# A change to a kernel

A Trainium2 kernel in raw Bass. Each change is traced through the code before it is run; then its result is given, and at the end why.

## The inputs

From the reference program:

~~~python
kernel_name = 'mk_macaron_d1_jaxref_r4_5df440'
~~~

The reference program's inputs, by name, type and shape:

~~~text
L0_attn_x: float32 [1, 4096, 256]
L0_attn_wq: float32 [256, 256]
L0_attn_bq: float32 [256]
L0_attn_wk: float32 [256, 256]
L0_attn_bk: float32 [256]
L0_attn_wv: float32 [256, 256]
L0_attn_bv: float32 [256]
L0_attn_wo: float32 [256, 256]
L0_attn_bo: float32 [256]
L0_ffn_wqkv: float32 [2, 256, 1536]
L0_ffn_q_scale: float32 [2, 64]
L0_ffn_k_scale: float32 [2, 64]
L0_ffn_wo: float32 [2, 512, 256]
L0_ffn_ln_g: float32 [2, 256]
L0_ffn_ln_b: float32 [2, 256]
L0_ffn_w1: float32 [2, 256, 1364]
L0_ffn_b1: float32 [2, 1364]
L0_ffn_w2: float32 [2, 682, 256]
L0_ffn_b2: float32 [2, 256]
~~~

## The kernel

This version passes the check below. Parts that the changes do not touch are left out, as marked.

~~~python
from collections import namedtuple
from contextlib import ExitStack
import numpy as np
import concourse.bass as bass
from concourse import mybir
F32 = mybir.dt.float32
BF16 = mybir.dt.bfloat16
ALU = mybir.AluOpType
ACT = mybir.ActivationFunctionType
AX = mybir.AxisListType
P = 128
D = 256
KC = D // P
S = 4096
NT = S // P
DEPTH = 2
WH = 8
WD = 64
INNER = WH * WD
HID = int(D * 4 * 2 / 3)
NC = -(-HID // P)
NH = 16
HD = D // NH
GT = 4
NG = NT // GT
# ... lines 26 to 32 stand in the diff
    return Tile(2 * p + slot, 2 * (p + before) + slot, slot, p + before)
def exists(pair, odd, ahead):
    return not isinstance(pair, int) or 0 <= 2 * pair + odd + ahead < NT
def pass_gate(eng, sem, semaphore, value):
    eng.wait_ge(semaphore, value)
    eng.sem_inc(sem.gates_passed, 1)
def stepped(eng, step, first, last):
    for s in range(first, 2):
        step(s // 2, s % 2)
    with eng.Fori(1, NT // 2 - 1) as pair:
        for odd in range(2):
            step(pair, odd)
    for s in range(NT - 2, last + 1):
        step(s // 2, s % 2)
def window_attention(nc, m, sem, before):
    with ExitStack() as ctx:
        def sb(name, shape, dt=F32):
            return ctx.enter_context(nc.sbuf_tensor(name + m.tag, shape, dt))
        def ps(name, shape, dt=F32):
            return ctx.enter_context(nc.psum_tensor(name + m.tag, shape, dt))
        X, h = m.X, sb("h", [P, 2, D])
        hT = sb("hT", [P, 2, KC, P])
        rope_raw = sb("rope_raw", [P, 2, 4, WD])
        rope = sb("rope", [P, 2, 4, WD])
        squares = sb("squares", [P, 2, INNER])
        ssq = sb("ssq", [P, 2, 2 * WH])
        rnorm = sb("rnorm", [P, 2, 2 * WH])
# ... lines 60 to 66 stand in the diff
        smax = sb("smax", [P, 2, WH])
        nbias = sb("nbias", [P, 2, WH])
        probs = sb("probs", [P, 2, WH, 2 * P])
# ... lines 70 to 84 stand in the diff
            nc.sync.dma_start(m.wqkv[:], m.wqkv_dram[m.layer]).then_inc(sem.w_attn_in, 16)
            nc.sync.dma_start(m.scales[:], m.scales_dram[m.layer].partition_broadcast(P)).then_inc(sem.w_attn_in, 16)
            nc.sync.dma_start(m.wo[:], m.wo_dram[m.layer]).then_inc(sem.w_attn_in, 16)
            def load(pair, odd):
                a = tile_at(pair, before, odd)
                if exists(pair, odd, -2):
                    sp.wait_ge(sem.hT_made, a.count - 1)
                    sp.wait_ge(sem.rope_made, a.count - 1)
                nc.sync.dma_start(h[:, a.slot, 0:P], X[:, a.place, 0:P]).then_inc(sem.h_in[a.slot], 16)
                nc.sync.dma_start(h[1:P, a.slot, P:D], X[0:P - 1, a.place, P:D]).then_inc(sem.h_in[a.slot], 16)
                last = m.zeros[0:1, 0:P] if not exists(pair, odd, -1) else X[P - 1:P, a.place - 1, P:D]
                nc.sync.dma_start(h[0:1, a.slot, P:D], last).then_inc(sem.h_in[a.slot], 16)
                nc.sync.dma_start(rope_raw[:, a.slot], m.rope_dram[a.place]).then_inc(sem.rope_in[a.slot], 16)
            for s in range(2):
                load(s // 2, s % 2)
            with sp.Fori(1, NT // 2) as pair:
                for odd in range(2):
                    load(pair, odd)
            for dst, src in m.mlp_weights(m.layer):
                nc.sync.dma_start(dst, src).then_inc(sem.w_mlp_in, 16)
        @block.tensor
        def _(pe):
            def step(pair, odd):
                cur, nxt, nxt2, prv = (tile_at(pair, before, odd, k) for k in (0, 1, 2, -1))
                is_cur, is_nxt, is_nxt2, is_prv = (exists(pair, odd, k) for k in (0, 1, 2, -1))
                is_prv2 = exists(pair, odd, -2)
                if is_cur:
                    pe.wait_ge(sem.qk_rotated, cur.count + 1)
                    for c, slot in ((0, QT), (1, KT)):
                        if is_prv:
                            pe.wait_ge(sem.masked, WH * prv.count + 4 + 2 * c)
                        for j in range(WH // 2):
                            mm = nc.tensor.transpose(ring[:, slot, j * P:(j + 1) * P], qk[:, c, j * P:(j + 1) * P], m.ident[:])
                        mm.then_inc(sem.qkT_made, 1)
                if is_nxt2:
                    pe.wait_ge(sem.h_in[nxt2.slot], 48 * nxt2.turn + 48)
                    if is_prv:
                        pe.wait_ge(sem.masked, WH * prv.count + 8)
                    elif is_nxt:
                        pe.wait_ge(sem.hT_copied, nxt.count + 1)
                    for c in range(KC):
# ... lines 126 to 188 stand in the diff
                    for c in range(KC):
# ... lines 190 to 200 stand in the diff
            def step(pair, odd):
                cur, nxt, nxt2, prv = (tile_at(pair, before, odd, k) for k in (0, 1, 2, -1))
# ... lines 203 to 230 stand in the diff
        @block.vector
        def _(dve):
            def step(pair, odd):
                cur, nxt, nxt2, prv = (tile_at(pair, before, odd, k) for k in (0, 1, 2, -1))
# ... lines 235 to 272 stand in the diff
                    H = WD // 2
                    nc.vector.tensor_tensor(cr[:, :, :, 0:H], raw[:, :, :, H:WD],
# ... lines 275 to 284 stand in the diff
            def scale_tables(pair, odd, ahead):
                a = tile_at(pair, before, odd, ahead)
                pool.wait_ge(sem.rope_in[a.slot], 16 * a.turn + 16)
                if exists(pair, odd, ahead - 2):
# ... lines 289 to 316 stand in the diff
        def sb(name, shape, dt=F32):
            return ctx.enter_context(nc.sbuf_tensor(name + m.tag, shape, dt))
        def ps(name, shape, dt=F32):
            return ctx.enter_context(nc.psum_tensor(name + m.tag, shape, dt))
        X, h = m.X, sb("mh", [P, GT, D])
        stats = sb("stats", [P, GT, nc.vector.BN_STATS_DIM])
        mv = sb("mv", [P, GT, 2])
        shifted_var = sb("shifted_var", [P, GT])
        rstd = sb("rstd", [P, GT])
        hn = sb("hn", [P, GT, D])
        hT = sb("mhT", [P, KC, GW])
        gate = sb("gate", [P, 2, GW])
        u = sb("u", [P, NC, GW])
        xb = sb("xb", [P, GT, D])
        turn_ps = ps("turn_ps", [P, 2, 4, P])
        ag_ps = ps("ag_ps", [P, 2, 2, GW])
        y_ps = ps("y_ps", [P, 2, 512])
        block = ctx.enter_context(nc.Block())
        def groups(eng, body):
            with eng.Fori(0, NG - 1) as g:
                body(g, before + g, True)
            body(NG - 1, before + NG - 1, False)
        @block.sync
        def _(sp):
            def load(g, count, first):
                if not first:
                    sp.wait_ge(sem.ln_applied, GT * count)
                nc.sync.dma_start(h[:, :, 0:P], X[:, bass.ds(g * GT, GT), 0:P]).then_inc(sem.mh_in, 16)
                nc.sync.dma_start(h[1:P, :, P:D], X[0:P - 1, bass.ds(g * GT, GT), P:D]).then_inc(sem.mh_in, 16)
                before_group = m.zeros[0:1, 0:P] if first else X[P - 1:P, g * GT - 1, P:D]
                nc.sync.dma_start(h[0:1, 0, P:D], before_group).then_inc(sem.mh_in, 16)
                nc.sync.dma_start(h[0:1, 1:GT, P:D], X[P - 1:P, bass.ds(g * GT, GT - 1), P:D]).then_inc(sem.mh_in, 16)
            load(0, before, True)
            with sp.Fori(1, NG) as g:
                load(g, before + g, False)
        @block.tensor
        def _(pe):
            def turn(count):
                for t in range(GT):
# ... lines 356 to 358 left out
                    for c in range(KC):
                        mm = nc.tensor.transpose(turn_ps[:, t % 2, c], hn[:, t, c * P:(c + 1) * P], m.ident[:])
                    mm.then_inc(sem.mhT_made, 1)
            pe.wait_ge(sem.w_mlp_in, m.w_mlp_count(before))
            turn(before)
            def body(g, count, more):
                pe.wait_ge(sem.mhT_copied, GT * count + GT)
                for c, w in enumerate(widths):
                    if c >= 2:
                        pe.wait_ge(sem.u_made, NC * count + c - 1)
                    for half in range(2):
                        for k in range(KC):
                            mm = nc.tensor.matmul(ag_ps[0:w, c % 2, half], m.w1[:, k, half * HID + c * P:half * HID + c * P + w],
                                                  hT[:, k], start=(k == 0), stop=(k == KC - 1))
# ... lines 373 to 375 left out
                for t in range(GT):
# ... lines 377 to 380 left out
                    for c, w in enumerate(widths):
# ... lines 382 to 386 left out
        def _(act):
            act.wait_ge(sem.w_mlp_in, m.w_mlp_count(before))
            def body(g, count, more):
                for c, w in enumerate(widths):
# ... lines 391 to 396 left out
        def _(dve):
            def layernorm(count):
# ... lines 399 to 401 left out
                for t in range(GT):
                    pass_gate(dve, sem, sem.stats_made, GT * count + t + 1)
                    nc.vector.bn_aggr(mv[:, t], stats[:, t]).then_inc(sem.mv_made, 1)
                dve.wait_ge(sem.rstd_made, count + 1)
                for t in range(GT):
                    nc.vector.tensor_scalar(hn[:, t], h[:, t], mv[:, t, 0:1], rstd[:, t:t + 1], ALU.subtract, ALU.mult).then_inc(sem.ln_applied, 1)
            def hidden(c, w, count):
                dve.wait_ge(sem.gelu_made, NC * count + c + 1)
                nc.vector.scalar_tensor_tensor(out=u[0:w, c], in0=ag_ps[0:w, c % 2, 0], scalar=m.b1[0:w, 0, c:c + 1],
                                               in1=gate[0:w, c % 2], op0=ALU.add, op1=ALU.mult).then_inc(sem.u_made, 1)
            def copy_turned(t, count):
                dve.wait_ge(sem.mhT_made, GT * count + t + 1)
                for k in range(KC):
                    mm = nc.vector.tensor_scalar(hT[:, k, t * P:(t + 1) * P], turn_ps[:, t % 2, k],
                                                 m.ln[:, 0, k:k + 1], m.ln[:, 1, k:k + 1], ALU.mult, ALU.add)
                mm.then_inc(sem.mhT_copied, 1)
            dve.wait_ge(sem.w_mlp_in, m.w_mlp_count(before))
            layernorm(before)
            for t in range(GT):
                copy_turned(t, before)
            def body(g, count, more):
                for c, w in enumerate(widths):
                    if c == 2 and more:
                        layernorm(count + 1)
                    if c == 0 and not isinstance(count, int) or c == 0 and count > before:
# ... lines 427 to 431 left out
                for t in range(GT):
# ... lines 433 to 435 left out
                    nc.vector.tensor_tensor(X[:, g * GT + t], xb[:, t], y_ps[:, t % 2, 0:D], ALU.add).then_inc(sem.mx_added, 1)
            groups(dve, body)
        @block.gpsimd
        def _(pool):
            def rstds(count):
                pass_gate(pool, sem, sem.mv_made, GT * count + GT)
                nc.gpsimd.tensor_scalar(shifted_var[:], mv[:, :, 1], EPS, None, ALU.add).then_inc(sem.eps_added, 1)
                pool.wait_ge(sem.eps_added, count + 1)
                nc.gpsimd.tensor_tensor(rstd[:], shifted_var[:], m.minus_half[:, 0:GT], ALU.pow).then_inc(sem.rstd_made, 1)
            pool.wait_ge(sem.w_mlp_in, m.w_mlp_count(before))
            rstds(before)
            def body(g, count, more):
                if not isinstance(count, int) or count > before:
                    pool.wait_ge(sem.mx_added, GT * count)
                nc.gpsimd.tensor_tensor(xb[:], X[:, bass.ds(g * GT, GT)], m.b2[:].unsqueeze(1).broadcast_to([P, GT, D]), ALU.add).then_inc(sem.xb_made, 1)
# ... lines 451 to 455 left out
def rejoin(nc, m, sem, base, scale, store, normalise):
    X = m.X
    with ExitStack() as ctx:
        def sb(name, shape, dt=F32):
            return ctx.enter_context(nc.sbuf_tensor(name + m.tag, shape, dt))
# ... lines 461 to 467 left out
        joined, stats_made, mv_made, eps_added, rstd_made = (
            ctx.enter_context(nc.semaphore(n + m.tag)) for n in ("joined", "jstats_made", "jmv_made", "jeps", "jrstd_made"))
# ... lines 470 to 473 left out
        def _(sp):
            for q in range(NQ if base is not None else 0):
                if scale is None:
                    nc.sync.dma_start(X[:, q * CT:(q + 1) * CT], chunk(base, q)).then_inc(base_in[q], 16)
# ... lines 478 to 482 left out
        def _(act):
            if store is not None:
                for q in range(NQ):
                    act.wait_ge(joined, q + 1)
                    nc.scalar.dma_start(chunk(store, q), X[:, q * CT:(q + 1) * CT]).then_inc(stored[q], 16)
# ... lines 488 to 490 left out
        def _(dve):
            if scale is not None:
                for q in range(NQ):
                    dve.wait_ge(base_in[q], 16)
                    x = X[:, q * CT:(q + 1) * CT].rearrange("p t d -> p (t d)")
                    nc.vector.scalar_tensor_tensor(out=x, in0=x, scalar=scale, in1=part[:, q % 2].rearrange("p t d -> p (t d)"),
                                                   op0=ALU.mult, op1=ALU.add).then_inc(joined, 1)
            if normalise:
                for q in range(NQ):
# ... lines 500 to 505 left out
                    for t in range(CT):
                        nc.vector.bn_stats(stats[:, t], X[:, q * CT + t]).then_inc(stats_made, 1)
# ... lines 508 to 515 left out
        def _(pool):
            if normalise:
                for q in range(NQ):
                    pool.wait_ge(mv_made, CT * (q + 1))
                    nc.gpsimd.tensor_scalar(shifted_var[:], mv[:, :, 1], EPS, None, ALU.add).then_inc(eps_added, 1)
                    pool.wait_ge(eps_added, q + 1)
                    nc.gpsimd.tensor_tensor(rstd[:], shifted_var[:], m.minus_half[:, 0:CT], ALU.pow).then_inc(rstd_made, 1)
def project_heads(nc, m, sem):
    X = m.X
    with ExitStack() as ctx:
        def sb(name, shape, dt=F32):
            return ctx.enter_context(nc.sbuf_tensor(name, shape, dt))
        def ps(name, shape, dt=F32):
            return ctx.enter_context(nc.psum_tensor(name, shape, dt))
# ... lines 530 to 538 left out
        tab = sb("c_tab", [P, 2, 2, 2, HD])
# ... lines 540 to 553 left out
        def _(sp):
            nc.sync.dma_start(w[:], m.cwqkv_dram).then_inc(w_in, 16)
            nc.sync.dma_start(bias[:], m.cbias_dram.partition_broadcast(P)).then_inc(w_in, 16)
            def load(pair, odd):
# ... lines 558 to 562 left out
                nc.sync.dma_start(x[:, a.slot], X[:, a.place]).then_inc(tile_in[a.slot], 16)
                nc.sync.dma_start(tab[:, a.slot], m.crope_dram[a.place]).then_inc(tile_in[a.slot], 16)
# ... lines 565 to 580 left out
        def _(pe):
            def step(pair, odd):
# ... lines 583 to 615 left out
        def _(act):
            def step(pair, odd):
                if exists(pair, odd, 1):
                    a = tile_at(pair, 0, odd, 1)
                    act.wait_ge(xT_made, a.count + 1)
                    nc.scalar.copy(xT[:, a.slot], xT_ps[:, 0:D].rearrange("p (c t) -> p c t", t=P)).then_inc(xT_copied, 1)
                if exists(pair, odd, -1):
# ... lines 623 to 626 left out
                    nc.scalar.copy(parts[:, a.slot, :, 0], rot[:, a.slot]).then_inc(high_made, 1)
                    act.wait_ge(rest_made, a.count + 1)
                    nc.scalar.copy(parts[:, a.slot, :, 1], rest[:, a.slot]).then_inc(mid_made, 1)
                if exists(pair, odd, -2):
# ... lines 631 to 633 left out
                    for qk in range(2):
                        act.wait_ge(partsT_made, 2 * a.count + 1 + qk)
                        nc.scalar.copy(partsT[:, a.slot, 6 * qk:6 * qk + 6], partsT_ps[:, qk, 0:6]).then_inc(partsT_copied, 1)
            stepped(act, step, -1, NT + 1)
        @block.vector
        def _(dve):
            dve.wait_ge(w_in, 32)
            def step(pair, odd):
                if exists(pair, odd, 0):
# ... lines 643 to 646 left out
                    nc.vector.tensor_tensor(qkb[:, a.slot].rearrange("p c n -> p (c n)"), qk_ps[:], bias[:, 0:2 * D], ALU.add).then_inc(qk_biased, 1)
                    pass_gate(dve, sem, v_summed, a.count + 1)
                    nc.vector.tensor_tensor(m.V[:, a.place, :, 0:HD], v_ps[:, 0:D].rearrange("p (h d) -> p h d", d=HD),
                                            bias[:, 2 * D:3 * D].rearrange("p (h d) -> p h d", d=HD), ALU.add).then_inc(v_biased, 1)
# ... lines 651 to 654 left out
                    nc.vector.tensor_tensor(turned[:, a.slot].rearrange("p c (h d) -> p c h d", d=HD),
                                            qkb[:, a.slot].rearrange("p c (h d) -> p c h d", d=HD),
                                            tab[:, a.slot, :, 0].unsqueeze(2).broadcast_to([P, 2, NH, HD]), ALU.mult).then_inc(turned_made, 1)
# ... lines 658 to 665 left out
        def _(pool):
            nc.gpsimd.memset(m.V[:, :, :, HD:HD + 1], 1.0)
            def step(pair, odd):
# ... lines 669 to 687 left out
                nc.gpsimd.tensor_tensor(rot[:, a.slot], turned[:, a.slot], crossed[:, a.slot], ALU.add).then_inc(rot_made, 1)
# ... lines 689 to 718 left out
def causal_attention(nc, m, sem):
    with ExitStack() as ctx:
        def sb(name, shape, dt=F32):
            return ctx.enter_context(nc.sbuf_tensor(name, shape, dt))
        def ps(name, shape, dt=F32):
            return ctx.enter_context(nc.psum_tensor(name, shape, dt))
# ... lines 725 to 730 left out
        probs = sb("d_probs", [P, 4, 2, GW])
# ... lines 732 to 741 left out
        o_ps = ps("d_o", [P, 2, 512])
# ... lines 743 to 772 left out
        def _(pe):
            def chunk(h, b, i, slot):
# ... lines 775 to 778 left out
                last = c == t // GT
# ... lines 780 to 800 left out
            def scores(h, b, n):
# ... lines 802 to 837 left out
            def body(h, b, more):
                for quad in range(NQUAD):
# ... lines 840 to 843 left out
                    for j in range(2):
                        if quad + 1 < NQUAD:
                            scores(h, b, 2 * quad + 2 + j)
                        elif more:
                            scores(h + 1, 1 - b, j)
# ... lines 849 to 854 left out
        def _(act):
            act.sem_inc(exp_made, FREE_ST)
            act.sem_inc(o_read, FREE_O)
            def copy_sums(h, g):
                quad = (g + 1) * (g + 2) // 2 - 1
                act.wait_ge(pv_done, FREE_PROBS + len(PAIRS) * h + 2 * quad + 2)
                nc.scalar.copy(sums[:, g % 2], o_ps[:, g % 2]).then_inc(o_read, 1)
            def body(h, b, more):
                for n, (g, j0) in enumerate(PAIRS):
# ... lines 864 to 866 left out
                    nc.scalar.activation(probs[:, n % 4, :, col:GW], st[:, n % 2, :, col:GW], ACT.Exp).then_inc(exp_made, 1)
# ... lines 868 to 872 left out
        def _(dve):
            def split_maxima(h):
                nc.vector.tensor_reduce(neg_max[:], chunk_max[:], AX.X, ALU.max, negate=True).then_inc(max_made, 1)
# ... lines 876 to 883 left out
            def item(h, b, which, more):
                n, slot = item_count(h, which, more), item_slot(h, b, which, more)
                kind, i = which
                if kind == "chunk":
# ... lines 888 to 890 left out
                    nc.vector.tensor_reduce(chunk_max[:, t, c:c + 1], s_ps[:, slot, 0:w], AX.X, ALU.max).then_inc(s_read, 1)
# ... lines 892 to 901 left out
                else:
                    pass_gate(dve, sem, s_made, n + 1)
                    nc.vector.tensor_reduce(m.O[:, GT * i:GT * (i + 1), h],
                                            s_ps[:, slot].rearrange("p (t c d) -> p t d c", t=GT, c=4)[:, :, 0:HD + 1],
                                            AX.X, ALU.add).then_inc(s_read, 1)
# ... lines 907 to 917 left out
        def _(pool):
# ... lines 919 to 921 left out
            def body(h, b, more):
                if more:
                    pass_gate(pool, sem, pv_done, FREE_PROBS + len(PAIRS) * h)
                    nc.gpsimd.tensor_copy(vh[:, 1 - b, :, 0:HD + 1], m.V[:, :, h + 1]).then_inc(v_in, 1)
            heads(pool, body)
def project_out(nc, m, sem):
    X = m.X
    with ExitStack() as ctx:
        def sb(name, shape, dt=F32):
            return ctx.enter_context(nc.sbuf_tensor(name, shape, dt))
        def ps(name, shape, dt=F32):
            return ctx.enter_context(nc.psum_tensor(name, shape, dt))
        names = "e_w_in recip_made o_made oT_made oT_copied y_made base_made joined".split()
        w_in, recip_made, o_made, oT_made, oT_copied, y_made, base_made, joined = (ctx.enter_context(nc.semaphore("e_" + n)) for n in names)
# ... lines 936 to 940 left out
        oT = sb("e_oT", [P, 2, KC, P])
# ... lines 942 to 944 left out
        oT_ps = ps("e_oT_ps", [P, 2, 512])
        y_ps = ps("e_y_ps", [P, 2, 512])
        block = ctx.enter_context(nc.Block())
        @block.sync
        def _(sp):
            nc.sync.dma_start(w[:], m.cwo_dram).then_inc(w_in, 16)
            nc.sync.dma_start(bias[:], m.cbo_dram.partition_broadcast(P)).then_inc(w_in, 16)
            def load(pair, odd):
                a = tile_at(pair, 0, odd)
                if exists(pair, odd, -2):
                    sp.wait_ge(base_made, a.count - 1)
                nc.sync.dma_start(mid[:, a.slot], m.mid_dram[bass.ts(a.place, P)]).then_inc(mid_in[a.slot], 16)
# ... lines 957 to 962 left out
        def _(pe):
            def step(pair, odd):
                if exists(pair, odd, 0):
                    a = tile_at(pair, 0, odd)
                    pe.wait_ge(o_made, a.count + 1)
                    if exists(pair, odd, -2):
                        pe.wait_ge(oT_copied, a.count - 1)
                    for c in range(KC):
                        mm = nc.tensor.transpose(oT_ps[:, a.slot, c * P:(c + 1) * P], o[:, a.slot, c * P:(c + 1) * P], m.ident[:])
                    mm.then_inc(oT_made, 1)
                if exists(pair, odd, -1):
                    a = tile_at(pair, 0, odd, -1)
                    pe.wait_ge(oT_copied, a.count + 1)
# ... lines 976 to 979 left out
                    for c in range(KC):
                        mm = nc.tensor.matmul(y_ps[:, a.slot, 0:D], oT[:, a.slot, c], w[:, c], start=(c == 0), stop=(c == KC - 1))
                    mm.then_inc(y_made, 1)
            stepped(pe, step, 0, NT)
        @block.scalar
        def _(act):
            def step(pair, odd):
                if exists(pair, odd, 0):
                    a = tile_at(pair, 0, odd)
                    act.wait_ge(oT_made, a.count + 1)
                    if exists(pair, odd, -2):
                        act.wait_ge(y_made, a.count - 1)
                    nc.scalar.copy(oT[:, a.slot], oT_ps[:, a.slot, 0:D].rearrange("p (c t) -> p c t", t=P)).then_inc(oT_copied, 1)
                if exists(pair, odd, -1):
                    a = tile_at(pair, 0, odd, -1)
                    act.wait_ge(joined, a.count + 1)
                    nc.scalar.dma_start(m.late_dram[bass.ts(a.place, P)], late[:, a.slot]).then_inc(late_out[a.slot], 16)
            stepped(act, step, 0, NT)
# ... lines 998 to 1000 left out
        def _(dve):
            def step(pair, odd):
                if exists(pair, odd, 0):
                    a = tile_at(pair, 0, odd)
                    nc.vector.reciprocal(recip[:, a.slot], m.O[:, a.place, :, HD]).then_inc(recip_made, 1)
                    pass_gate(dve, sem, recip_made, a.count + 1)
                    if exists(pair, odd, -2):
                        pass_gate(dve, sem, oT_made, a.count - 1)
                    nc.vector.tensor_tensor(o[:, a.slot].rearrange("p (h d) -> p h d", d=HD), m.O[:, a.place, :, 0:HD],
                                            recip[:, a.slot].unsqueeze(2).broadcast_to([P, NH, HD]), ALU.mult).then_inc(o_made, 1)
                if exists(pair, odd, -1):
                    a = tile_at(pair, 0, odd, -1)
                    dve.wait_ge(base_made, a.count + 1)
                    if exists(pair, odd, -3):
                        dve.wait_ge(late_out[a.slot], 16 * a.turn)
                    dve.wait_ge(y_made, a.count + 1)
                    nc.vector.tensor_tensor(late[:, a.slot], base[:, a.slot], y_ps[:, a.slot, 0:D], ALU.add).then_inc(joined, 1)
                    pass_gate(dve, sem, joined, a.count + 1)
                    nc.vector.tensor_copy(X[:, a.place], late[:, a.slot])
            stepped(dve, step, 0, NT)
        @block.gpsimd
        def _(pool):
            pool.wait_ge(w_in, 32)
            def step(pair, odd):
                if exists(pair, odd, 0):
                    a = tile_at(pair, 0, odd)
                    pool.wait_ge(mid_in[a.slot], 16 * a.turn + 16)
                    if exists(pair, odd, -2):
                        pool.wait_ge(joined, a.count - 1)
# ... lines 1030 to 1036 stand in the diff
class Memory:
    pass
def window_masks():
    i, j = np.arange(P)[:, None], np.arange(P)[None, :]
    own = np.where(j > i, NEG, 0.0)
    past = np.where(j < i, NEG, 0.0)
    even, odd = np.concatenate([own, past], 1), np.concatenate([past, own], 1)
    first = np.concatenate([own, np.full((P, P), NEG)], 1)
    return np.stack([even, odd, first], 1).astype(np.float32)
def window_tables():
    half = np.arange(0, WD, 2, dtype=np.float32)
    inv = (np.float32(1.0) / np.float32(10000.0) ** (half / np.float32(WD))).astype(np.float32)
    t = np.arange(S, dtype=np.float32)
    freqs = t[:, None] * inv[None, :]
    base = (half + np.float32(0.4 * WD)) / np.float32(1.4 * WD)
    power = (t - np.float32(S // 2)) / np.float32(P // 2)
    scale = base[None, :].astype(np.float64) ** power[:, None].astype(np.float64)
    two = lambda a: np.concatenate([a, a], -1)
    cos, sin = two(np.cos(freqs.astype(np.float64))), np.sin(freqs.astype(np.float64))
    sin = np.concatenate([-sin, sin], -1)
    scale = two(scale)
    tables = np.stack([8.0 * cos * scale, 8.0 * sin * scale, cos / scale, sin / scale], 1)
    return np.ascontiguousarray(tables.reshape(NT, P, 4, WD).astype(np.float32))
def build(nc, a, out, stage=99):
    with ExitStack() as ctx:
        m, made = Memory(), {}
        def sb(name, shape, dt=F32):
            return ctx.enter_context(nc.sbuf_tensor(name, shape, dt))
# ... lines 1065 to 1068 left out
        sem = namedtuple("Semaphores", made)(**made)
        m.X = sb("X", [P, NT, D])
        m.ident = sb("ident", [P, P])
# ... lines 1072 to 1076 left out
        m.minus_half = sb("minus_half", [P, 2 * WH])
        m.wqkv = sb("wqkv", [P, KC, 3 * INNER])
        m.wo = sb("wo", [P, INNER // P, D])
        m.scales = sb("scales", [P, 4, WD])
# ... lines 1081 to 1085 left out
        m.wqkv_dram = a["wqkv"].rearrange("l (c p) n -> l p c n", p=P)
        m.wo_dram = a["wo"].rearrange("l (c p) n -> l p c n", p=P)
        m.scales_dram = a["scales"]
        m.rope_dram = a["rope"]
# ... lines 1090 to 1106 left out
        m.half = lambda h, b: (h - b) // 2
        m.w_mlp_count = lambda before: before * (16 * 6 // NG) + 96
        m.w_attn_count = lambda before: before * (48 // (NT // 2)) + 48
        with nc.Block() as block:
            @block.sync
            def _(sp):
                nc.sync.dma_start(m.ident[:], a["ident"]).then_inc(sem.consts_in, 16)
# ... lines 1114 to 1118 left out
            def _(pool):
                nc.gpsimd.memset(m.zeros[:], 0.0)
                nc.gpsimd.memset(m.minus_half[:], -0.5)
# ... lines 1122 to 1148 left out
    both = np.stack([cos, sin], 1)
# ... lines 1150 to 1155 left out
def arrays(i):
    f = lambda n: np.ascontiguousarray(i["L0_" + n])
    swap = lambda s: np.concatenate([s[:, WD // 2:], s[:, :WD // 2]], 1)
# ... lines 1159 to 1163 left out
    return {
        "x": f("attn_x").reshape(S, D),
        "wqkv": f("ffn_wqkv"), "wo": f("ffn_wo"), "scales": np.ascontiguousarray(np.stack([qs, swap(qs), ks, swap(ks)], 1)),
# ... lines 1167 to 1170 left out
        "rope": window_tables(), "masks": window_masks(), "ident": np.eye(P, dtype=np.float32),
# ... lines 1172 to 1183 left out
~~~

## The check

Each version is built for the chip and then run in the instruction-level simulator with its race detector on. The run must end, and the outputs must be finite and agree with the reference within bounds. A version can fail by a data race, a semaphore race, a deadlock, NaN or inf, wrong values, a read of memory that it has not written, or a refusal by the build. The simulator fills memory that was never written with NaN and refuses most reads of bytes that still belong to an earlier tile.

## Change 1, to the kernel above

~~~diff
--- before.py
+++ after.py
@@ -26,7 +26,6 @@
 GW = GT * P
 NEG = -1e30
 EPS = 1e-5
-HEAD_ORDER = [0, 2, 1, 3, 4, 6, 5, 7]
 Tile = namedtuple("Tile", "place count slot turn")
 def tile_at(pair, before, odd, ahead=0):
     p, slot = pair + (odd + ahead) // 2, (odd + ahead) % 2
@@ -60,7 +59,7 @@
         turned = sb("turned", [P, 2, INNER])
         crossed = sb("crossed", [P, 2, INNER])
         qk = sb("qk", [P, 2, INNER])
-        qT = sb("qT", [P, WH // 2, P])
+        qT = sb("qT", [P, WH // 2, 2, P])
         kT = sb("kT", [P, WH // 2, 2, P])
         v = sb("v", [P, 2, INNER])
         scores = sb("scores", [P, WH, 2 * P])
@@ -70,15 +69,14 @@
         psum_row = sb("psum_row", [P, 2, WH])
         rsum = sb("rsum", [P, 2, WH])
         probsT = sb("probsT", [P, WH, 2, P])
-        o = sb("o", [P, INNER])
         oT = sb("oT", [P, INNER // P, P])
         qkv_ps = ps("qkv_ps", [P, 3, INNER])
-        out_ps = ps("out_ps", [P, INNER])
+        o_ps = ps("o_ps", [P, INNER // P, P])
         ring = ps("ring", [P, 4, INNER])
         QT, KT, HT = 0, 1, 2
         PT = [3, 0, 1, 2]
         SC = [3, 0, 1, 2]
-        OS = 3
+        OUT = 3
         block = ctx.enter_context(nc.Block())
         @block.sync
         def _(sp):
@@ -126,63 +124,60 @@
                         mm = nc.tensor.transpose(ring[:, HT, c * P:(c + 1) * P], h[:, nxt2.slot, c * P:(c + 1) * P], m.ident[:])
                     mm.then_inc(sem.hT_made, 1)
                 if is_prv:
-                    for n in range(4):
-                        pe.wait_ge(sem.probs_made, WH * prv.count + 2 * n + 2)
+                    for n in range(WH // 2):
+                        pe.wait_ge(sem.probs_normal, WH * prv.count + 2 * n + 2)
                         if n == 0 and is_prv2:
-                            pe.wait_ge(sem.o_made, prv.count)
+                            pe.wait_ge(sem.x_added, prv.count)
                         if n in (1, 2) and is_cur:
-                            pe.wait_ge(sem.qkT_copied, 2 * cur.count + n)
+                            pe.wait_ge(sem.qkT_copied, 3 * cur.count + n + 1)
                         if n == 3 and is_nxt2:
                             pe.wait_ge(sem.hT_copied, nxt2.count + 1)
                         for i in range(2):
                             for b in range(2):
                                 mm = nc.tensor.transpose(ring[:, PT[n], (2 * i + b) * P:(2 * i + b + 1) * P],
-                                                         probs[:, prv.slot, HEAD_ORDER[2 * n + i], b * P:(b + 1) * P], m.ident[:])
+                                                         probs[:, prv.slot, 2 * n + i, b * P:(b + 1) * P], m.ident[:])
                         mm.then_inc(sem.pT_made, 1)
                 if is_cur:
-                    pe.wait_ge(sem.qkT_copied, 2 * cur.count + 2)
+                    pe.wait_ge(sem.qkT_copied, 3 * cur.count + 3)
                     if not is_prv:
-                        pe.wait_ge(sem.window_cleared, before // (NT // 2) * 2 + 2)
+                        pe.wait_ge(sem.window_cleared, before // (NT // 2) * 4 + 4)
                         pe.wait_ge(sem.hT_copied, nxt2.count + 1)
-                    for half in range(2):
+                    for n in range(WH // 2):
                         if is_prv:
-                            pe.wait_ge(sem.pT_copied, 4 * prv.count + 2 * half + 2)
-                        for n in range(4):
-                            head = 4 * half + n
-                            row = WD * (head % 2)
-                            mm = nc.tensor.matmul(ring[:, SC[2 * half + n % 2], (n // 2) * 2 * P:(n // 2 + 1) * 2 * P],
-                                                  qT[row:row + WD, head // 2],
-                                                  kT[row:row + WD, head // 2].rearrange("p b t -> p (b t)"), start=True, stop=True)
-                            if n >= 2:
-                                mm.then_inc(sem.scores_made, 1)
+                            pe.wait_ge(sem.pT_copied, 4 * prv.count + n + 1)
+                        for i in range(2):
+                            mm = nc.tensor.matmul(ring[:, SC[n], i * 2 * P:(i + 1) * 2 * P], qT[:, n, i],
+                                                  kT[:, n].rearrange("p b t -> p (b t)"), start=True, stop=True)
+                        mm.then_inc(sem.scores_made, 1)
                 if is_prv:
                     pe.wait_ge(sem.pT_copied, 4 * prv.count + 4)
                     pe.wait_ge(sem.v_copied, prv.count + 1)
-                    if is_cur:
-                        pe.wait_ge(sem.masked, WH * cur.count + 2)
-                    for head in range(WH):
+                    if is_prv2:
+                        pe.wait_ge(sem.oT_copied, prv.count)
+                    for n in range(WH // 2):
                         for b in range(2):
-                            mm = nc.tensor.matmul(ring[:, OS, head * WD:(head + 1) * WD], probsT[:, head, b],
-                                                  v[:, b, head * WD:(head + 1) * WD], start=(b == 0), stop=(b == 1))
+                            for i in range(2):
+                                mm = nc.tensor.matmul(o_ps[i * WD:(i + 1) * WD, n], v[:, b, (2 * n + i) * WD:(2 * n + i + 1) * WD],
+                                                      probsT[:, 2 * n + i, b], start=(b == 0), stop=(b == 1))
                     mm.then_inc(sem.o_summed, 1)
-                if is_nxt:
-                    pe.wait_ge(sem.hT_copied, nxt.count + 1)
-                    if not exists(pair, odd, 0):
+                if is_nxt2:
+                    pe.wait_ge(sem.hT_copied, nxt2.count + 1)
+                    if not is_nxt:
                         pe.wait_ge(sem.w_attn_in, m.w_attn_count(before))
-                    if is_cur:
-                        pe.wait_ge(sem.qk_read, cur.count + 1)
+                    else:
+                        pe.wait_ge(sem.qk_read, nxt.count + 1)
                     for j in range(2):
                         for c in range(KC):
-                            mm = nc.tensor.matmul(qkv_ps[:, j], hT[:, nxt.slot, c], m.wqkv[:, c, j * INNER:(j + 1) * INNER],
+                            mm = nc.tensor.matmul(qkv_ps[:, j], hT[:, nxt2.slot, c], m.wqkv[:, c, j * INNER:(j + 1) * INNER],
                                                   start=(c == 0), stop=(c == KC - 1))
                     mm.then_inc(sem.qk_made, 1)
                 if is_prv:
-                    pe.wait_ge(sem.o_made, prv.count + 1)
-                    if is_prv2:
-                        pe.wait_ge(sem.x_added, prv.count)
+                    pe.wait_ge(sem.oT_copied, prv.count + 1)
+                    if is_cur:
+                        pe.wait_ge(sem.masked, WH * cur.count + 2)
                     for j in range(INNER // P):
-                        mm = nc.tensor.transpose(out_ps[:, j * P:(j + 1) * P], o[:, j * P:(j + 1) * P], m.ident[:])
-                    mm.then_inc(sem.oT_made, 1)
+                        mm = nc.tensor.matmul(ring[:, OUT, 0:D], oT[:, j], m.wo[:, j], start=(j == 0), stop=(j == INNER // P - 1))
+                    mm.then_inc(sem.out_made, 1)
                 if is_nxt:
                     if is_cur:
                         pe.wait_ge(sem.v_copied, cur.count + 1)
@@ -190,11 +185,6 @@
                         mm = nc.tensor.matmul(qkv_ps[:, 2], hT[:, nxt.slot, c], m.wqkv[:, c, 2 * INNER:3 * INNER],
                                               start=(c == 0), stop=(c == KC - 1))
                     mm.then_inc(sem.v_made, 1)
-                if is_prv:
-                    pe.wait_ge(sem.oT_copied, prv.count + 1)
-                    for j in range(INNER // P):
-                        mm = nc.tensor.matmul(out_ps[:, 0:D], oT[:, j], m.wo[:, j], start=(j == 0), stop=(j == INNER // P - 1))
-                    mm.then_inc(sem.out_made, 1)
             stepped(pe, step, -2, NT)
         @block.scalar
         def _(act):
@@ -203,28 +193,29 @@
                 is_cur, is_nxt, is_nxt2, is_prv = (exists(pair, odd, k) for k in (0, 1, 2, -1))
                 if is_cur:
                     act.wait_ge(sem.qkT_made, 2 * cur.count + 1)
-                    nc.scalar.copy(qT[:], ring[:, QT].rearrange("p (j t) -> p j t", t=P)).then_inc(sem.qkT_copied, 1)
+                    for i in range(2):
+                        rows = slice(i * WD, (i + 1) * WD)
+                        nc.scalar.copy(qT[rows, :, i], ring[rows, QT].rearrange("p (j t) -> p j t", t=P)).then_inc(sem.qkT_copied, 1)
                     act.wait_ge(sem.qkT_made, 2 * cur.count + 2)
                     nc.scalar.copy(kT[:, :, cur.slot], ring[:, KT].rearrange("p (j t) -> p j t", t=P)).then_inc(sem.qkT_copied, 1)
                 if is_nxt2:
                     act.wait_ge(sem.hT_made, nxt2.count + 1)
                     nc.scalar.copy(hT[:, nxt2.slot], ring[:, HT, 0:D].rearrange("p (c t) -> p c t", t=P)).then_inc(sem.hT_copied, 1)
                 if is_prv:
-                    for n in range(4):
+                    for n in range(WH // 2):
                         act.wait_ge(sem.pT_made, 4 * prv.count + n + 1)
-                        a = HEAD_ORDER[2 * n]
-                        nc.scalar.copy(probsT[:, a:a + 3:2], ring[:, PT[n]].rearrange("p (i b t) -> p i b t", i=2, b=2)).then_inc(sem.pT_copied, 1)
+                        nc.scalar.copy(probsT[:, 2 * n:2 * n + 2], ring[:, PT[n]].rearrange("p (i b t) -> p i b t", i=2, b=2)).then_inc(sem.pT_copied, 1)
                 if is_cur:
-                    for n, head in enumerate(HEAD_ORDER):
-                        if n % 4 == 0:
-                            act.wait_ge(sem.nbias_made, 2 * cur.count + n // 4 + 1)
+                    for head in range(WH):
+                        if head % 4 == 0:
+                            act.wait_ge(sem.nbias_made, 2 * cur.count + head // 4 + 1)
                         nc.scalar.activation(probs[:, cur.slot, head], scores[:, head], ACT.Exp,
                                              bias=nbias[:, cur.slot, head:head + 1], scale=rnorm[:, cur.slot, head:head + 1],
                                              accum_out=psum_row[:, cur.slot, head:head + 1]).then_inc(sem.probs_made, 1)
-                if is_nxt:
-                    act.wait_ge(sem.qk_made, nxt.count + 1)
-                    if is_cur:
-                        act.wait_ge(sem.ssq_made, cur.count + 1)
+                if is_nxt2:
+                    act.wait_ge(sem.qk_made, nxt2.count + 1)
+                    if is_nxt:
+                        act.wait_ge(sem.ssq_made, nxt.count + 1)
                     for j in range(2):
                         nc.scalar.activation(squares[:, j], qkv_ps[:, j], ACT.Square).then_inc(sem.squared, 1)
             stepped(act, step, -2, NT)
@@ -235,38 +226,39 @@
                 is_cur, is_nxt, is_nxt2, is_prv = (exists(pair, odd, k) for k in (0, 1, 2, -1))
                 if is_cur:
                     mask = m.mask_first if not is_prv else m.masks[:, cur.slot]
-                    for n, head in enumerate(HEAD_ORDER):
-                        if n % 2 == 0:
-                            pass_gate(dve, sem, sem.scores_made, 4 * cur.count + n // 2 + 1)
-                        c = n % 2
-                        nc.vector.tensor_tensor_reduce(out=scores[:, head], in0=ring[:, SC[n // 2], c * 2 * P:(c + 1) * 2 * P], in1=mask,
+                    for head in range(WH):
+                        n, i = head // 2, head % 2
+                        if i == 0:
+                            pass_gate(dve, sem, sem.scores_made, 4 * cur.count + n + 1)
+                        nc.vector.tensor_tensor_reduce(out=scores[:, head], in0=ring[:, SC[n], i * 2 * P:(i + 1) * 2 * P], in1=mask,
                                                        scale=1.0, scalar=-3e38, op0=ALU.add, op1=ALU.max,
                                                        accum_out=smax[:, cur.slot, head:head + 1]).then_inc(sem.masked, 1)
-                        if n % 4 == 3:
-                            k = 4 * (n // 4)
-                            dve.wait_ge(sem.masked, WH * cur.count + n + 1)
+                        if head % 4 == 3:
+                            k = 4 * (head // 4)
+                            dve.wait_ge(sem.masked, WH * cur.count + head + 1)
                             nc.vector.scalar_tensor_tensor(out=nbias[:, cur.slot, k:k + 4], in0=smax[:, cur.slot, k:k + 4], scalar=-1.0,
                                                            in1=rnorm[:, cur.slot, k:k + 4], op0=ALU.mult, op1=ALU.mult).then_inc(sem.nbias_made, 1)
                 if is_prv:
-                    dve.wait_ge(sem.probs_made, WH * prv.count + WH)
-                    nc.vector.reciprocal(rsum[:, prv.slot], psum_row[:, prv.slot]).then_inc(sem.rsum_made, 1)
-                    dve.wait_ge(sem.rsum_made, prv.count + 1)
                     dve.wait_ge(sem.o_summed, prv.count + 1)
-                    nc.vector.tensor_tensor(o[:].rearrange("p (h d) -> p h d", d=WD), ring[:, OS].rearrange("p (h d) -> p h d", d=WD),
-                                            rsum[:, prv.slot].unsqueeze(2).broadcast_to([P, WH, WD]), ALU.mult).then_inc(sem.o_made, 1)
+                    nc.vector.tensor_copy(oT[:], o_ps[:]).then_inc(sem.oT_copied, 1)
                 if is_cur:
                     dve.wait_ge(sem.v_made, cur.count + 1)
                     nc.vector.tensor_copy(v[:, cur.slot], qkv_ps[:, 2]).then_inc(sem.v_copied, 1)
-                if is_prv:
-                    dve.wait_ge(sem.oT_made, prv.count + 1)
-                    nc.vector.tensor_copy(oT[:], out_ps[:].rearrange("p (j t) -> p j t", t=P)).then_inc(sem.oT_copied, 1)
-                if is_nxt:
-                    dve.wait_ge(sem.squared, 2 * nxt.count + 2)
-                    dve.wait_ge(sem.rope_made, nxt.count + 1)
-                    if is_cur:
-                        dve.wait_ge(sem.qk_rotated, cur.count + 1)
+                    for half in range(2):
+                        k = 4 * half
+                        dve.wait_ge(sem.probs_made, WH * cur.count + k + 4)
+                        nc.vector.reciprocal(rsum[:, cur.slot, k:k + 4], psum_row[:, cur.slot, k:k + 4]).then_inc(sem.rsum_made, 1)
+                        dve.wait_ge(sem.rsum_made, 2 * cur.count + half + 1)
+                        for head in range(k, k + 4):
+                            nc.vector.tensor_scalar(probs[:, cur.slot, head], probs[:, cur.slot, head],
+                                                    rsum[:, cur.slot, head:head + 1], None, ALU.mult).then_inc(sem.probs_normal, 1)
+                if is_nxt2:
+                    dve.wait_ge(sem.squared, 2 * nxt2.count + 2)
+                    dve.wait_ge(sem.rope_made, nxt2.count + 1)
+                    if is_nxt:
+                        dve.wait_ge(sem.qk_rotated, nxt.count + 1)
                     raw = qkv_ps[:, 0:2].rearrange("p c (h d) -> p c h d", d=WD)
-                    tab = rope[:, nxt.slot].rearrange("p (c f) d -> p c f d", f=2)
+                    tab = rope[:, nxt2.slot].rearrange("p (c f) d -> p c f d", f=2)
                     nc.vector.tensor_tensor(turned[:].rearrange("p c (h d) -> p c h d", d=WD), raw,
                                             tab[:, :, 0].unsqueeze(2).broadcast_to([P, 2, WH, WD]), ALU.mult)
                     cr = crossed[:].rearrange("p c (h d) -> p c h d", d=WD)
@@ -275,10 +267,12 @@
                                             tab[:, :, 1, 0:H].unsqueeze(2).broadcast_to([P, 2, WH, H]), ALU.mult)
                     nc.vector.tensor_tensor(cr[:, :, :, H:WD], raw[:, :, :, 0:H],
                                             tab[:, :, 1, H:WD].unsqueeze(2).broadcast_to([P, 2, WH, H]), ALU.mult).then_inc(sem.qk_read, 1)
-                    nc.vector.tensor_reduce(ssq[:, nxt.slot], squares[:].rearrange("p c (h d) -> p (c h) d", d=WD), AX.X, ALU.add).then_inc(sem.ssq_made, 1)
+                    nc.vector.tensor_reduce(ssq[:, nxt2.slot], squares[:].rearrange("p c (h d) -> p (c h) d", d=WD), AX.X, ALU.add).then_inc(sem.ssq_made, 1)
                 if is_prv:
                     dve.wait_ge(sem.out_made, prv.count + 1)
-                    nc.vector.tensor_tensor(X[:, prv.place], X[:, prv.place], out_ps[:, 0:D], ALU.add).then_inc(sem.x_added, 1)
+                    nc.vector.tensor_tensor(X[:, prv.place], X[:, prv.place], ring[:, OUT, 0:D], ALU.add).then_inc(sem.x_added, 1)
+            for i in range(2):
+                nc.vector.memset(qT[i * WD:(i + 1) * WD, :, 1 - i], 0.0).then_inc(sem.window_cleared, 1)
             stepped(dve, step, -2, NT)
         @block.gpsimd
         def _(pool):
@@ -289,28 +283,30 @@
                     pool.wait_ge(sem.qk_read, a.count - 1)
                 nc.gpsimd.tensor_tensor(rope[:, a.slot], rope_raw[:, a.slot], m.scales[:], ALU.mult).then_inc(sem.rope_made, 1)
             def step(pair, odd):
-                cur, nxt, prv = (tile_at(pair, before, odd, k) for k in (0, 1, -1))
-                if exists(pair, odd, 2):
-                    if not exists(pair, odd, 0) and not exists(pair, odd, 1):
+                cur, last, last2 = (tile_at(pair, before, odd, -k) for k in (0, 1, 2))
+                if exists(pair, odd, 1):
+                    if not exists(pair, odd, 0):
                         pool.wait_ge(sem.w_attn_in, m.w_attn_count(before))
-                    scale_tables(pair, odd, 2)
-                if not exists(pair, odd, 1):
+                    scale_tables(pair, odd, 1)
+                if not exists(pair, odd, 0):
                     return
-                pass_gate(pool, sem, sem.ssq_made, nxt.count + 1)
-                nc.gpsimd.tensor_scalar(ssq[:, nxt.slot], ssq[:, nxt.slot], 1e-24, None, ALU.max).then_inc(sem.ssq_kept, 1)
-                pool.wait_ge(sem.ssq_kept, nxt.count + 1)
-                nc.gpsimd.tensor_tensor(rnorm[:, nxt.slot], ssq[:, nxt.slot], m.minus_half[:, 0:2 * WH], ALU.pow).then_inc(sem.rnorm_made, 1)
-                if exists(pair, odd, 0):
-                    pool.wait_ge(sem.qkT_made, 2 * cur.count + 2)
+                pass_gate(pool, sem, sem.ssq_made, cur.count + 1)
+                nc.gpsimd.tensor_scalar(ssq[:, cur.slot], ssq[:, cur.slot], 1e-24, None, ALU.max).then_inc(sem.ssq_kept, 1)
+                pool.wait_ge(sem.ssq_kept, cur.count + 1)
+                if exists(pair, odd, -2):
+                    pool.wait_ge(sem.probs_made, WH * last2.count + WH)
+                nc.gpsimd.tensor_tensor(rnorm[:, cur.slot], ssq[:, cur.slot], m.minus_half[:, 0:2 * WH], ALU.pow).then_inc(sem.rnorm_made, 1)
                 nc.gpsimd.tensor_tensor(turned[:, 1], turned[:, 1], crossed[:, 1], ALU.add).then_inc(sem.k_turned, 1)
+                if exists(pair, odd, -1):
+                    pool.wait_ge(sem.qkT_made, 2 * last.count + 2)
                 nc.gpsimd.tensor_tensor(qk[:, 0], turned[:, 0], crossed[:, 0], ALU.add)
-                pool.wait_ge(sem.rnorm_made, nxt.count + 1)
-                pool.wait_ge(sem.k_turned, nxt.count + 1)
+                pool.wait_ge(sem.rnorm_made, cur.count + 1)
+                pool.wait_ge(sem.k_turned, cur.count + 1)
                 nc.gpsimd.tensor_tensor(qk[:, 1].rearrange("p (h d) -> p h d", d=WD), turned[:, 1].rearrange("p (h d) -> p h d", d=WD),
-                                        rnorm[:, nxt.slot, WH:2 * WH].unsqueeze(2).broadcast_to([P, WH, WD]), ALU.mult).then_inc(sem.qk_rotated, 1)
+                                        rnorm[:, cur.slot, WH:2 * WH].unsqueeze(2).broadcast_to([P, WH, WD]), ALU.mult).then_inc(sem.qk_rotated, 1)
             nc.gpsimd.memset(kT[:, :, 1], 0.0).then_inc(sem.window_cleared, 1)
             nc.gpsimd.memset(v[:, 1], 0.0).then_inc(sem.window_cleared, 1)
-            stepped(pool, step, -2, NT)
+            stepped(pool, step, -1, NT - 1)
 def mlp(nc, m, sem, before):
     widths = [min(P, HID - c * P) for c in range(NC)]
     with ExitStack() as ctx:
@@ -1030,7 +1026,7 @@
                     nc.gpsimd.tensor_tensor(base[:, a.slot], mid[:, a.slot], bias[:], ALU.add).then_inc(base_made, 1)
             stepped(pool, step, 0, NT)
 ATTENTION_SEMS = """h_in:2 rope_in:2 w_attn_in rope_made hT_made hT_copied qkT_made qkT_copied pT_made pT_copied
-    scores_made masked nbias_made probs_made rsum_made o_summed o_made oT_made oT_copied out_made x_added
+    scores_made masked nbias_made probs_made rsum_made probs_normal o_summed oT_copied out_made x_added
     qk_made v_made v_copied squared qk_read ssq_made ssq_kept rnorm_made k_turned qk_rotated window_cleared""".split()
 MLP_SEMS = """mh_in w_mlp_in stats_made mv_made eps_added rstd_made ln_applied mhT_made mhT_copied ag_made gelu_made
     u_made y_made xb_made mx_added""".split()
~~~

### Trace

1. The diff, in order.
   - `HEAD_ORDER` is removed.
   - `qT` becomes `[P, 4, 2, P]` and `o` goes. PSUM `out_ps` becomes `o_ps [P, 4, P]`, and ring index `OUT = 3` replaces `OS`.
   - PE: PT waits on `probs_normal`; scores contract over 128 rows; PV writes transposed results into `o_ps`; the qk projection is for `nxt2`; the out projection goes to ring bank 3; the o transposes go.
   - ACT: two `qT` copies, pairwise `probsT` copies, squares for `nxt2`.
   - DVE: heads in natural order, `oT` copied from `o_ps`, normalisation of `probs`, rotation for `nxt2`, two `qT` memsets.
   - Pool: runs -1..31 with `cur`, `last`, `last2`; rope one tile ahead.
   - Semaphores: `o_made`, `oT_made` out; `probs_normal` in.

2. Space. `qkv_ps` takes 3 banks, `o_ps` 4*128*4 = 2048 bytes is 1, ring 4: 8 in all. In SBUF `qT` grows by 2 KiB per partition and `o` frees 2 KiB. No growth.

3. Score values. Head 2n+i uses `qT[:, n, i]`. ACT fills rows `i*WD:(i+1)*WD` of variant i; the memset zeros rows i of variant 1-i, so both halves of each variant are written. The full-K product with `kT[:, n]` therefore keeps only head 2n+i. Are the zeros there before the first read? PE at tile 0 waits `before // (NT // 2) * 4 + 4`: two DVE and two Pool increments, all four needed (8 in the second layer). No subset can meet it. ACT and DVE write disjoint bytes of `qT`.

4. PV values. `v[:, b, 64 cols]` stationary and `probsT[:, head, b]` moving give [64, 128 queries] at partitions 0 or 64. Could the interleaved `start` for i=1 erase i=0's bits? The Trainium skill's PSUM page makes the clear one bank by the quadrants written; i=0 owns quadrants 0-1 and i=1 quadrants 2-3. So b=1 accumulates in both. The next n clears bits only, and earlier columns are finished. Row i*64+d of column block n is feature n*128+i*64+d, which is the row order of `m.wo[:, j]`. Normalising `probs` by `rsum` before PV replaces scaling after it.

5. Ring banks at a middle step s=10 (cur 10, prv 9, nxt2 12).
   - Bank 0: QT waits masked 76 (heads 0-3 of tile 9; `SC[1]` is heads 2,3). PT n=1 waits `qkT_copied` 32, both q halves. Score n=1 waits `pT_copied` 38.
   - Bank 1: KT waits masked 78; PT n=2 waits 33; score n=2 waits 39.
   - Bank 2: HT waits masked 80; PT n=3 waits `hT_copied` 13; score n=3 waits 40.
   - Bank 3: PT0 waits `x_added` 9 (tile 8's OUT read); score 0 waits 37; OUT waits masked 82, heads 0 and 1 of tile 10.
   At s=30 and s=32 some of these waits drop out. `probs_normal` of prv comes after every mask of prv on DVE through nbias and the exps, so the banks are read by then. At s=32 OUT follows `pT_copied` 4*31+4.

6. `o_ps`, `oT`, `v`. PV of 9 waits `oT_copied` 9, so tile 8 has been read. DVE overwrites `oT` only after `o_summed` 10; PE's out for tile 8 came earlier, and the skill's TensorE page says matmuls complete in program order. DVE writes `v` slot 0 for tile 10 after that same `o_summed` 10, so PV of 9, which reads tile 8's values there, is done. PV of 9 needs `v_copied` 10, made in DVE step 9.

7. The removed `probs_made` wait for prv: does `scores` lose its WAR guard? DVE step 9 now waits `probs_made` 8*9+4 then 8*9+8 before normalising, so step 10's writes to `scores` follow all tile 9 exps. `probs` slot 0 at tile 10 is rewritten by ACT after `nbias_made`, hence after PE's scores 10, behind the PT transposes of tile 8. PE reads normalised heads 2n, 2n+1 at `WH*prv + 2n + 2`, matching the head loop's order. `psum_row` follows the same chain.

8. The shifted qk stage.
   - `qkv_ps` banks 0-1 for tile 12 wait `qk_read` 12, after tile 11's DVE reads; those follow both squares, so ACT and DVE do not meet in a bank.
   - `squares` wait `ssq_made` 12.
   - `turned`, `crossed` and `ssq` slot 0 for tile 12 wait `qk_rotated` 12, so Pool has finished tiles 10 and 11.
   - `hT` slot 0 is still needed by v of tile 10, issued in PE step 9, before tile 12's HT transposes in step 10.
   - V of 11 reads slot 1, rewritten only after step 11's transposes.

9. Pool. `rnorm[cur.slot]` waits `probs_made` `WH*last2.count + WH`; that also covers DVE's nbias read of last2. `qk` waits `qkT_made` `2*last.count + 2` before either half is written; the `turned[:, 1]` update moved above it touches nothing PE reads. The rope table for tile a waits `qk_read` a.count-1, which is tile a-2, the same slot. Different Q7 cores are no concern: each operand stays on its own partitions.

10. Deadlock, first trips.
    - s=-2: PE transposes h0, ACT copies, PE waits weights and makes qk0, ACT squares, DVE waits rope 0 from Pool step -1.
    - s=-1: qk1 needs `qk_read` 1, done. V0 follows. DVE needs rope 1 and `qk_rotated` 1. Pool step 0 scales rope 1 without waiting, then takes `ssq_made` 1.
    - s=0: PE takes `qk_rotated` 1; scores; qk2 needs `qk_read` 2, DVE step -1. DVE masks, copies v, normalises, then needs rope 2, which Pool step 1 makes after step 0; `qk_rotated` 2 needs `qkT_made` 2, already issued.

11. Deadlock, middle and end. DVE step 10's tail needs `qk_rotated` 12: Pool step 11 needs ssq of 11 (DVE step 9), probs of 9, `qkT_made` 22 from the top of PE step 10. Its squares need qk of 12, which PE issues after PV of 9 and before out. Out of 9 needs DVE's `oT` copy, which precedes the tail. V of 11 needs `v_copied` 11, before the tail too. Loads: tile 12 waits `hT_made` 11 and `rope_made` 11, from earlier steps. At s=32 PE does PT, PV and out for 31, and DVE finishes X; Pool ended at 31 with no waiter left. No cycle.

12. X. `h` of tile 10 reads tile 9's last row; X of 9 is written in DVE step 10, after tile 10's h was transposed in PE step 8. Ordered.

13. Operands. ACT reading PSUM rows 64-127 is legal, each output starts at 0 or 64, and DVE's `tensor_scalar` takes a [P, 1] scalar waited for through `rsum_made` `2*cur.count + half + 1`. Pool touches no PSUM.

14. Weighing. No unordered pair or cycle was found. The riskiest access is the pair of accumulations open together in `o_ps`, closed by the quadrant rule for partitions 0-63 and 64-127; next comes bank 3's third use, closed by `masked` `WH * cur.count + 2` and `x_added`. The forecast is that the version passes.

Verdict before the run: it passes the check (chance of passing: 84 in 100).

### Result

The version passed the check.

## Why change 1 passed

A near version failed with a data race:

~~~text
RaceCondition: Serialization hazard (Pool instruction with Q7 core 4 writing SBUF partitions 64-79 then Pool instruction with Q7 core 0 writing SBUF partitions 64-79): the earlier instruction is Pool instruction #17 and engine Pool is only synchronized with Pool instructions through #15 when the current instruction issues; two Q7 cores both reading, or both writing, the same 16 SBUF partitions at the same time can corrupt data and hang the Pool engine (seen on trn2 hardware). Make the Pool engine wait for the earlier instruction's completion before it issues the current one.
Earlier instruction:
[cut]
~~~

From that version to this one:

~~~diff
--- before.py
+++ after.py
@@ -272,4 +272,6 @@
                     dve.wait_ge(sem.out_made, prv.count + 1)
                     nc.vector.tensor_tensor(X[:, prv.place], X[:, prv.place], ring[:, OUT, 0:D], ALU.add).then_inc(sem.x_added, 1)
+            for i in range(2):
+                nc.vector.memset(qT[i * WD:(i + 1) * WD, :, 1 - i], 0.0).then_inc(sem.window_cleared, 1)
             stepped(dve, step, -2, NT)
         @block.gpsimd
@@ -282,30 +284,28 @@
                 nc.gpsimd.tensor_tensor(rope[:, a.slot], rope_raw[:, a.slot], m.scales[:], ALU.mult).then_inc(sem.rope_made, 1)
             def step(pair, odd):
-                cur, nxt, nxt2 = (tile_at(pair, before, odd, k) for k in (0, 1, 2))
-                if exists(pair, odd, 3):
-                    if not exists(pair, odd, 2):
+                cur, last, last2 = (tile_at(pair, before, odd, -k) for k in (0, 1, 2))
+                if exists(pair, odd, 1):
+                    if not exists(pair, odd, 0):
                         pool.wait_ge(sem.w_attn_in, m.w_attn_count(before))
-                    scale_tables(pair, odd, 3)
-                if not exists(pair, odd, 2):
+                    scale_tables(pair, odd, 1)
+                if not exists(pair, odd, 0):
                     return
-                pass_gate(pool, sem, sem.ssq_made, nxt2.count + 1)
-                nc.gpsimd.tensor_scalar(ssq[:, nxt2.slot], ssq[:, nxt2.slot], 1e-24, None, ALU.max).then_inc(sem.ssq_kept, 1)
-                pool.wait_ge(sem.ssq_kept, nxt2.count + 1)
-                if exists(pair, odd, 0):
-                    pool.wait_ge(sem.probs_made, WH * cur.count + WH)
-                nc.gpsimd.tensor_tensor(rnorm[:, nxt2.slot], ssq[:, nxt2.slot], m.minus_half[:, 0:2 * WH], ALU.pow).then_inc(sem.rnorm_made, 1)
+                pass_gate(pool, sem, sem.ssq_made, cur.count + 1)
+                nc.gpsimd.tensor_scalar(ssq[:, cur.slot], ssq[:, cur.slot], 1e-24, None, ALU.max).then_inc(sem.ssq_kept, 1)
+                pool.wait_ge(sem.ssq_kept, cur.count + 1)
+                if exists(pair, odd, -2):
+                    pool.wait_ge(sem.probs_made, WH * last2.count + WH)
+                nc.gpsimd.tensor_tensor(rnorm[:, cur.slot], ssq[:, cur.slot], m.minus_half[:, 0:2 * WH], ALU.pow).then_inc(sem.rnorm_made, 1)
                 nc.gpsimd.tensor_tensor(turned[:, 1], turned[:, 1], crossed[:, 1], ALU.add).then_inc(sem.k_turned, 1)
-                if exists(pair, odd, 1):
-                    pool.wait_ge(sem.qkT_made, 2 * nxt.count + 2)
+                if exists(pair, odd, -1):
+                    pool.wait_ge(sem.qkT_made, 2 * last.count + 2)
                 nc.gpsimd.tensor_tensor(qk[:, 0], turned[:, 0], crossed[:, 0], ALU.add)
-                pool.wait_ge(sem.rnorm_made, nxt2.count + 1)
-                pool.wait_ge(sem.k_turned, nxt2.count + 1)
+                pool.wait_ge(sem.rnorm_made, cur.count + 1)
+                pool.wait_ge(sem.k_turned, cur.count + 1)
                 nc.gpsimd.tensor_tensor(qk[:, 1].rearrange("p (h d) -> p h d", d=WD), turned[:, 1].rearrange("p (h d) -> p h d", d=WD),
-                                        rnorm[:, nxt2.slot, WH:2 * WH].unsqueeze(2).broadcast_to([P, WH, WD]), ALU.mult).then_inc(sem.qk_rotated, 1)
+                                        rnorm[:, cur.slot, WH:2 * WH].unsqueeze(2).broadcast_to([P, WH, WD]), ALU.mult).then_inc(sem.qk_rotated, 1)
             nc.gpsimd.memset(kT[:, :, 1], 0.0).then_inc(sem.window_cleared, 1)
             nc.gpsimd.memset(v[:, 1], 0.0).then_inc(sem.window_cleared, 1)
-            for i in range(2):
-                nc.gpsimd.memset(qT[i * WD:(i + 1) * WD, :, 1 - i], 0.0).then_inc(sem.window_cleared, 1)
-            stepped(pool, step, -3, NT)
+            stepped(pool, step, -1, NT - 1)
 def mlp(nc, m, sem, before):
     widths = [min(P, HID - c * P) for c in range(NC)]
~~~

The fragile place is the zeroing of `qT`. Head pairs need zeros in rows 64 to 127 of variant 0, and one of the two memsets that write the zeros starts at partition 64. This version issues it on the Vector engine: `nc.vector.memset(qT[i * WD:(i + 1) * WD, :, 1 - i], 0.0)`.

The near version issued the same two memsets on Pool, after the full-height memsets of `kT` and `v`, with no wait between them. Counted from the operand's start partition, a 128-partition Pool memset gives partitions 64-79 to core 4, while one starting at 64 gives them to core 0. That is the pair of cores in the message. The earlier instruction, #17, is likely the `v` memset; the message as printed does not name it. Writing different tensors is no defence, since the rule goes by partitions.

The rule comes from the message; the Trainium skill's GPSIMD page supports its ground, that consecutive Pool instructions are no barrier between cores. Here every Pool operand in `window_attention` starts at partition 0, so each core keeps its own partitions. The zeros still reach PE in order through `window_cleared`, `* 4 + 4`. The Pool step was also shifted from -3 to -1; the message blames nothing there.

The trace in hindsight. Step 9 comes closest: "Different Q7 cores are no concern". That holds, but only because all the Pool operands there start at partition 0, which the trace did not say; nor did it ask why the `qT` memsets sit on the Vector engine. Step 3 checked their coverage and count correctly.

Step 10 is false in "Pool step 0 scales rope 1 without waiting": `scale_tables` waits `rope_in[a.slot]` for `16 * a.turn + 16`, which is 16 for tile 1 in the first layer. Only the `qk_read` wait is absent, and the load runs without needing Pool, so no cycle arises.

The other numbers recount correctly. The run settles the doubt over the interleaved starts in `o_ps` for the simulator; the quadrant rule of the PSUM page covers the chip.

To carry over. When a partial-partition memset or compute instruction goes on Pool, compare its start partition with those of nearby Pool instructions: where both read, or both write, overlapping partitions, a different start gives the same 16 partitions to another Q7 core, so a completion wait or an explicit drain is needed even for different tensors.
